# A change to a kernel

A Trainium2 kernel in raw Bass. Each change is traced through the code before it is run; then its result is given, and at the end why.

## The inputs

From the reference program:

~~~python
kernel_name = 'mk_sandwich_d2_jaxref_r8_d3a8d1'
~~~

The reference program's inputs, by name, type and shape:

~~~text
L0_attn_x: float32 [4, 512, 128]
L0_attn_norm_in_g: float32 [128]
L0_attn_norm_in_b: float32 [128]
L0_attn_Wqkv: float32 [6, 384, 128]
L0_attn_bqkv: float32 [6, 384]
L0_attn_Wo: float32 [6, 128, 128]
L0_attn_bo: float32 [6, 128]
L0_attn_ln1_g: float32 [6, 128]
L0_attn_ln1_b: float32 [6, 128]
L0_attn_ln2_g: float32 [6, 128]
L0_attn_ln2_b: float32 [6, 128]
L0_attn_W1: float32 [6, 512, 128]
L0_attn_b1: float32 [6, 512]
L0_attn_W2: float32 [6, 128, 512]
L0_attn_b2: float32 [6, 128]
L0_ffn_W_r: float32 [128, 128]
L0_ffn_W_k: float32 [128, 128]
L0_ffn_W_v: float32 [128, 128]
L0_ffn_mu_r: float32 [128]
L0_ffn_mu_k: float32 [128]
L1_attn_wq: float32 [128, 128]
L1_attn_wk: float32 [128, 128]
L1_attn_wv: float32 [128, 128]
L1_attn_wo: float32 [128, 128]
L1_attn_w_phase: float32 [128, 2]
L1_attn_carrier: float32 [16]
L1_attn_lock: float32 [16]
L1_attn_bandwidth: float32 [16]
L1_attn_active_mask: bool [16]
L1_ffn_W1: float32 [128, 32]
L1_ffn_b1: float32 [32]
L1_ffn_W2: float32 [32, 8]
L1_ffn_b2: float32 [8]
L1_ffn_Wa: float32 [8, 128, 512]
L1_ffn_Wb: float32 [8, 512, 128]
~~~

## The kernel

This version passes the check below. Parts that the changes do not touch are left out, as marked.

~~~python
from contextlib import ExitStack
import concourse.bass as bass
from concourse import mybir
P = 128
BATCH, SEQ = 4, 512
TILES = SEQ // P
HEADS, HEAD = 16, 8
GROUPS = 4
LANES = HEADS // GROUPS
PAIRS = HEADS // 2
LAYERS, HIDDEN = 6, 512
CHUNKS = HIDDEN // P
EXPERTS, ROUTER, TOP = 8, 32, 3
WINDOW = 125
# ... lines 15 to 19 left out
PARTS = 2
CONTRACT = MAXROW + PARTS
VW = HEAD + 1
EPS = 1e-5
# ... lines 24 to 29 stand in the diff
I32 = mybir.dt.int32
U32 = mybir.dt.uint32
# ... lines 32 to 37 left out
class Windowed:
    keys = TILES + 1
    fills = [[(0, 0, 256, 0), (1, 128, 256, 256)], [(2, 256, 256, 0), (3, 384, 256, 256)]]
    pieces = [[(0, 0, 128, 0), (1, 0, 256, 128), (2, 128, 128, 384)],
              [(2, 256, 128, 0), (3, 256, 256, 128), (4, 384, 128, 384)]]
# ... lines 43 to 48 stand in the diff
    pieces = [[(0, 0, 512, 0)], [(1, 128, 384, 0)], [(2, 256, 256, 0), (3, 384, 128, 256)]]
# ... lines 50 to 55 stand in the diff
        self.par = parity
        self.there = not isinstance(n, int) or 0 <= n < count
    def value(self, per, k):
        return self.n * per + k
def needed(value):
    return not isinstance(value, int) or value > 0
def count(eng, value):
    return value if isinstance(value, int) else eng.to_reg(value)
def attention(nc, env, geo, full, units, loop):
    NF, NQ = len(geo.fills), len(geo.pieces)
    PF, PQ = NF * HEADS, NQ * HEADS
    COUNT = units
    KT = geo.keys
    KW = KT * P
    K0 = KW - SEQ
    ident, identb = env["ident"], env["identb"]
    state = env["state"]
    source, result = env["source"], env["result"]
    with ExitStack() as ctx:
        def sb(name, shape, dt=F32):
            return ctx.enter_context(nc.sbuf_tensor(f"{geo.__name__}_{name}", shape, dt))
# ... lines 77 to 79 left out
        def sem(name):
            used.append(ctx.enter_context(nc.semaphore(f"{geo.__name__}_{name}")))
            return used[-1]
        wqk = sb("wqk", [P, 2 * P])
        wv = sb("wv", [P, P])
# ... lines 85 to 91 stand in the diff
        qparts, kparts = sb("qparts", [P, 3, SEQ], BF16), sb("kparts", [P, 3, KW], BF16)
        qpack = sb("qpack", [P, PAIRS, SEQ], BF16)
        kpack = sb("kpack", [P, PAIRS, KW], BF16)
        qz = sb("qz", [P, 2, HEADS, SEQ], BF16)
# ... lines 96 to 101 left out
        mrows = sb("mrows", [PARTS * HEADS // 2, SEQ], BF16)
# ... lines 103 to 106 left out
        ocat = sb("ocat", [P, SEQ])
        if full:
            w1, w2 = sb("w1", [P, HIDDEN]), sb("w2", [P, CHUNKS, P])
            dcols = sb("dcols", [P, DCOLS])
# ... lines 111 to 116 stand in the diff
        st_ps = [ps("st0"), ps("st1")]
# ... lines 118 to 124 stand in the diff
        v_proj, v_ready = sem("v_proj"), sem("v_ready")
        q_proj, k_proj = sem("q_proj"), sem("k_proj")
        q_bias, q_evac, k_evac = sem("q_bias"), sem("q_evac"), sem("k_evac")
        q_rest, k_rest, q_mid, k_mid = sem("q_rest"), sem("k_rest"), sem("q_mid"), sem("k_mid")
        q_lo, k_lo = sem("q_lo"), sem("k_lo")
# ... lines 130 to 132 left out
        mparts_turned, mrows_ready, max_loaded = sem("mparts_turned"), sem("mrows_ready"), sem("max_loaded")
        st_filled, exped, masked = sem("st_filled"), sem("exped"), sem("masked")
        summed, sums_ready = sem("summed"), sem("sums_ready")
        sums_turned, recip_ready, otok_ready = sem("sums_turned"), sem("recip_ready"), sem("otok_ready")
        otok_turned, ocat_ready, out_proj, y_ready = (sem("otok_turned"), sem("ocat_ready"), sem("out_proj"),
# ... lines 138 to 149 stand in the diff
            return vals[:, par, at:at + 32]
        def vview(par):
            return vals[:, par, 0:VALS].rearrange("p (t h c) -> p t h c", h=HEADS, c=VW)
        def layer(u):
            return u.n // BATCH
        def x_of(u):
            if isinstance(u.n, int):
                return source[:, u.n % BATCH, :]
            return source[:, bass.ds(u.n % BATCH, 1), :].rearrange("p a t -> p (a t)")
        def out_of(u):
            if isinstance(u.n, int):
                return result[:, u.n % BATCH, :]
# ... lines 162 to 168 stand in the diff
                body(k, k % 2)
# ... lines 170 to 183 stand in the diff
        def _(pe):
            def scores_t(c, h, q):
                at = h * NQ + q
# ... lines 187 to 193 left out
                for n, (kt, q0, nq, col) in enumerate(geo.pieces[q]):
                    mm = pe.matmul(st_ps[at % 2][:, col:col + nq], keys[0:CONTRACT, c.par, h // 2, kt * P:kt * P + P],
                                   qz[0:CONTRACT, c.par, h, q0:q0 + nq], start=True, stop=True)
                mm.then_inc(st_filled, 1)
            def scores(u, h, f):
                at = h * NF + f
                if needed(u.value(PF, at - 1)):
                    pe.wait_ge(maxed, u.value(PF, at - 1))
                if at == 0:
                    pe.wait_ge(heads_loaded, u.value(48, 48))
                for i, k0, nk, col in geo.fills[f]:
# ... lines 205 to 264 stand in the diff
                    if needed(d.value(2, 0)):
                        pe.wait_ge(z_ready, d.value(2, 0))
                if i == 0 and not full:
# ... lines 268 to 283 stand in the diff
            def turn_otok(d):
                pe.wait_ge(otok_ready, d.value(TILES, TILES))
                turn4(m0, lambda i: otok[:, i, :], otok_turned)
            def project_out(d):
                pe.wait_ge(ocat_ready, d.value(1, 1))
                pe.wait_ge(wd_loaded, (layer(d) + 1) * 16 * WD)
                pe.matmul(m1[:, :], wo[:, :], ocat[:, :], start=True, stop=True).then_inc(out_proj, 1)
            def turn_y(d, ln):
                pe.wait_ge(y_ready, d.value(2, ln + 1))
                if ln == 0:
                    pe.wait_ge(ocat_ready, d.value(1, 1))
# ... lines 295 to 373 stand in the diff
            def exponent(c, h, q):
                at = h * NQ + q
# ... lines 376 to 382 left out
            def copy_sums(u, g):
                act.wait_ge(summed, u.value(GROUPS, g + 1))
                if needed(u.value(TILES, 0)):
                    act.wait_ge(sums_turned, u.value(TILES, 0))
                act.copy(sums[:, g, :], sum_ps[:, :]).then_inc(sums_ready, 1)
            def evacuate_q(a):
                act.wait_ge(q_proj, a.value(1, 1))
                act.wait_ge(wa_loaded, (layer(a) + 1) * 16 * WA)
                if full:
                    act.mul(bqs[:, :], acols[:, BQ:BQ + 1], SCALE).then_inc(q_bias, 1)
                    act.wait_ge(q_bias, a.value(1, 1))
# ... lines 394 to 416 stand in the diff
                    act.wait_ge(out_proj, d.value(1, 0))
                act.copy(ocat[:, :], m0[:, :]).then_inc(ocat_ready, 1)
# ... lines 419 to 424 stand in the diff
                if ln == 0:
                    if needed(d.value(2, 0)):
                        act.wait_ge(y_ready, d.value(2, 0))
                    if needed(d.value(CHUNKS, 0)):
                        act.wait_ge(hid_proj, d.value(CHUNKS, 0))
                    act.wait_ge(wd_loaded, (layer(d) + 1) * 16 * WD)
                act.activation(xmid[:, :] if ln == 0 else out_of(d), (m0 if ln == 0 else m1)[:, :], ACT.Identity,
                               bias=dcols[:, shift:shift + 1], scale=dcols[:, gain:gain + 1]).then_inc(ln_ready, 1)
            def gelu(d):
                if needed(d.value(1, 0)):
                    act.wait_ge(ffn_proj, d.value(1, 0))
                for f in range(CHUNKS):
                    act.wait_ge(hid_proj, d.value(CHUNKS, f + 1))
                    act.activation(hid[:, f, :], (m1 if f % 2 else m0)[:, :], ACT.Gelu,
# ... lines 439 to 471 stand in the diff
            def maxima(u, h, f):
                at = count(dve, u.value(PF, h * NF + f + 1))
                dve.wait_ge(ready, READY)
                dve.wait_ge(filled, at)
                for n, (i, k0, nk, col) in enumerate(geo.fills[f]):
                    tt = dve.tensor_tensor_reduce(junk[:, h % 2 * TILES + i, 0:nk], fill_ps[(h * NF + f) % 2][:, col:col + nk],
                                                  env["mask"][:, env["mask"].shape[1] - nk:], 1.0, LOWEST,
                                                  ALU.add, ALU.max, mx[:, u.par, h, i:i + 1])
                tt.then_inc(maxed, 1)
            def parts(u, half):
# ... lines 482 to 524 left out
            def residual(d, ln):
# ... lines 526 to 532 left out
                else:
                    dve.wait_ge(ffn_proj, d.value(1, 1))
                    dve.scalar_tensor_tensor(out=y[:, 1, :], in0=m2[:, :], scalar=dcols[:, B2:B2 + 1], in1=xmid[:, :],
                                             op0=ALU.add, op1=ALU.add).then_inc(y_ready, 1)
            def normalise(d, ln):
                dve.wait_ge(y_turned, d.value(2, ln + 1))
# ... lines 539 to 570 stand in the diff
            if full:
                for par in range(2):
                    dve.memset(vview(par)[:, 1:, :, HEAD:VW], 1.0)
                    one = dve.tensor_scalar(vview(par)[:, 0, :, HEAD:VW], vview(par)[:, 0, :, HEAD:VW],
                                            env["last_row"][:, 0:1], None, ALU.add)
                one.then_inc(ready, 1)
            else:
# ... lines 578 to 620 stand in the diff
            def mask(c, h):
                g, j = divmod(h, LANES)
                at = count(pool, c.value(PQ, NQ * (h + 1)))
                pool.wait_ge(ready, READY)
# ... lines 625 to 640 left out
            def mask_first(c, g):
                at = count(pool, c.value(GROUPS * MASKS, g * MASKS + 2 * LANES))
                pool.wait_ge(ready, READY)
                pool.wait_ge(masked, at)
                first = WINDOW + 1
                late = probs[:, g % 2, :, :].rearrange("p j (t two q) -> p j t two q", two=2, q=P)[:, :, :, 1, first:]
# ... lines 647 to 687 stand in the diff
            w = env["weights"]
            def row(name, l):
                t = w[name]
                if isinstance(l, int):
# ... lines 692 to 697 left out
            def load_v(l):
                sp.dma_start(wv[:, :], row("wv", l)).then_inc(wv_loaded, 16)
                if full:
                    sp.dma_start(bvb[:, :], row("bvb", l)).then_inc(wv_loaded, 16)
            def load_d(l):
                sp.dma_start(wo[:, :], row("wo", l)).then_inc(wd_loaded, 16)
                if full:
# ... lines 705 to 725 stand in the diff
                sp.wait_ge(q_lo, at)
                if needed(a.value(48, 0)):
                    at = count(sp, a.value(48, 0))
                    sp.wait_ge(ready, READY)
# ... lines 730 to 752 left out
            def load_max(u, half):
# ... lines 754 to 756 left out
                sp.wait_ge(mrows_ready, at)
                sp.dma_start(qz[MAXROW:CONTRACT, u.par, H * half:H * (half + 1), :], mrows[:, :]).then_inc(max_loaded, 16)
            load_a(0)
            load_v(0)
# ... lines 761 to 797 stand in the diff
                    step(k, k % 4)
# ... lines 799 to 805 stand in the diff
        @block.gpsimd
# ... lines 807 to 809 left out
def rows_phase(nc, env, name, src, rounds, dest, after=None):
    stream, rows = env["stream"], env["rows"]
    ident = env["ident"]
    with ExitStack() as ctx:
        def sb(n, shape, dt=F32):
            return ctx.enter_context(nc.sbuf_tensor(f"{name}_{n}", shape, dt))
        used = []
        def sem(n):
            used.append(ctx.enter_context(nc.semaphore(f"{name}_{n}")))
            return used[-1]
        turned_out = [ctx.enter_context(nc.psum_tensor(f"{name}_out{b}", [P, 512], F32)) for b in range(BATCH)]
        turned_in = [ctx.enter_context(nc.psum_tensor(f"{name}_in{b}", [P, 512], F32)) for b in range(BATCH)]
        stats, mv = sb("stats", [P, BATCH * TILES, 6]), sb("mv", [P, BATCH * TILES, 2])
        veps, rstd = sb("veps", [P, BATCH * TILES]), sb("rstd", [P, BATCH * TILES])
        z = sb("z", [P, BATCH, TILES * P])
        src_turned, stats_ready, mv_ready = sem("src_turned"), sem("stats_ready"), sem("mv_ready")
        veps_ready, rstd_ready, scaled = sem("veps_ready"), sem("rstd_ready"), sem("scaled")
# ... lines 827 to 918 left out
        def sb(n, shape, dt=F32):
            return ctx.enter_context(nc.sbuf_tensor(f"mix_{n}", shape, dt))
        used = []
        def sem(n):
            used.append(ctx.enter_context(nc.semaphore(f"mix_{n}")))
            return used[-1]
# ... lines 925 to 929 left out
        r_proj, k_proj, v_proj = sem("r_proj"), sem("k_proj"), sem("v_proj")
# ... lines 931 to 976 left out
def gate_phase(nc, env, src):
    import math
    N = BATCH * TILES
    with ExitStack() as ctx:
        def sb(n, shape, dt=F32):
            return ctx.enter_context(nc.sbuf_tensor(f"gate_{n}", shape, dt))
        used = []
        def sem(n):
            used.append(ctx.enter_context(nc.semaphore(f"gate_{n}")))
            return used[-1]
        ph_ps = ctx.enter_context(nc.psum_tensor("gate_bank", [P, 512], F32))
        wph, active_int = env["w_phase"], env["active_int"]
        heads = env["head_rows"]
# ... lines 990 to 1071 left out
def experts_phase(nc, env, src, dest):
    with ExitStack() as ctx:
        def sb(n, shape, dt=F32):
            return ctx.enter_context(nc.sbuf_tensor(f"moe_{n}", shape, dt))
        used = []
        def sem(n):
            used.append(ctx.enter_context(nc.semaphore(f"moe_{n}")))
            return used[-1]
        jobs = [(b, r) for b in range(BATCH) for r in range(TOP)]
        hid_ps = [ctx.enter_context(nc.psum_tensor(f"moe_h{i}", [P, 512], F32)) for i in range(4)]
        z_ps = [ctx.enter_context(nc.psum_tensor(f"moe_z{i}", [P, 512], F32)) for i in range(2)]
        r_ps = ctx.enter_context(nc.psum_tensor("moe_r", [P, 512], F32))
        w1, w2, b1, b2, pick = (env[n] for n in ("rw1", "rw2", "rb1", "rb2", "pick"))
# ... lines 1085 to 1091 left out
        hid = sb("hid", [P, 2, CHUNKS, SEQ])
# ... lines 1093 to 1097 left out
        hid_proj, hid_ready, z_proj, z_added = sem("hid_proj"), sem("hid_ready"), sem("z_proj"), sem("z_added")
# ... lines 1099 to 1182 left out
        def sb(n, shape, dt=F32):
            return ctx.enter_context(nc.sbuf_tensor(n, shape, dt))
# ... lines 1185 to 1247 left out
    half = P // 2
    phase = np.arange(SEQ, dtype=np.float32)[:, None] / (
        np.float32(10000.0) ** (np.arange(half, dtype=np.float32) / np.float32(half - 1)))[None, :]
# ... lines 1251 to 1302 left out
~~~

## The check

Each version is built for the chip and then run in the instruction-level simulator with its race detector on. The run must end, and the outputs must be finite and agree with the reference within bounds. A version can fail by a data race, a semaphore race, a deadlock, NaN or inf, wrong values, a read of memory that it has not written, or a refusal by the build. The simulator fills memory that was never written with NaN and refuses most reads of bytes that still belong to an earlier tile.

## Change 1, to the kernel above

~~~diff
--- before.py
+++ after.py
@@ -24,6 +24,7 @@
 LOG_EPS = 1e-6
 NEG = -1e30
 LOWEST = -3.0e38
+SLOTS = HEADS
 SCALE = float(1.0 / HEAD ** 0.5)
 F32 = mybir.dt.float32
 BF16 = mybir.dt.bfloat16
@@ -43,6 +44,10 @@
     widths = [512, 512]
     values = [(0, 0, 0, 128), (1, 128, 0, 256), (2, 384, 128, 256), (3, 640, 256, 256), (4, 896, 384, 128)]
     width = 1024
+    split = 3
+    maxima = {4: (0,), 5: (1,), 6: (2,), 7: (3,), 8: (4,), 9: (5,), 10: (6, 7), 11: (8, 9), 12: (10, 11), 13: (12, 13),
+              14: (14,), 15: (15,)}
+    place = {2: "middle", 0: "last", 1: "last", 12: "last", 13: "last", 14: "last", 15: "last"}
 class Causal:
     keys = TILES
     fills = [[(0, 0, 128, 0), (1, 0, 256, 128)], [(2, 0, 384, 0)], [(3, 0, 512, 0)]]
@@ -50,6 +55,9 @@
     widths = [512, 384, 384]
     values = [(0, 0, 0, 512), (1, 512, 128, 384), (2, 896, 256, 256), (3, 1152, 384, 128)]
     width = 1280
+    split = 1
+    maxima = Windowed.maxima
+    place = {}
 class Unit:
     def __init__(self, n, parity, count, base=None):
         self.n = n
@@ -85,7 +93,7 @@
         acols = sb("acols", [P, 2])
         bvb = sb("bvb", [P, P])
         wo = sb("wo", [P, P])
-        xs = sb("xs", [P, SEQ])
+        xs = sb("xs", [P, 2, SEQ])
         bqs = sb("bqs", [P, 1])
         zeros = sb("zeros", [P, P])
         qf, kf = sb("qf", [P, SEQ]), sb("kf", [P, KW])
@@ -111,6 +119,7 @@
             y = sb("y", [P, 2, SEQ])
             stats, mv = sb("stats", [P, TILES, 6]), sb("mv", [P, TILES, 2])
             veps, rstd = sb("veps", [P, TILES]), sb("rstd", [P, TILES])
+            minus_mean, offset = sb("minus_mean", [P, TILES]), sb("offset", [P, TILES])
             ztok = sb("ztok", [P, TILES, P])
             xmid = sb("xmid", [P, SEQ])
             hid = env["rows"]
@@ -118,7 +127,6 @@
         fill_ps = [ps("fill0"), ps("fill1")]
         sum_ps = ps("sum")
         m0, m1, m2 = ps("m0"), ps("m1"), ps("m2")
-        m2b = m2[:, :].bitcast(BF16)
         ready = sem("ready")
         wa_loaded, wv_loaded, wd_loaded = sem("wa_loaded"), sem("wv_loaded"), sem("wd_loaded")
         x_loaded = sem("x_loaded")
@@ -138,12 +146,14 @@
                                                       sem("y_ready"))
         y_turned, stats_ready, mv_ready = sem("y_turned"), sem("stats_ready"), sem("mv_ready")
         veps_ready, rstd_ready, z_ready = sem("veps_ready"), sem("rstd_ready"), sem("z_ready")
+        offset_ready = sem("offset_ready")
         z_turned, ln_ready = sem("z_turned"), sem("ln_ready")
         hid_proj, hid_ready, ffn_proj = sem("hid_proj"), sem("hid_ready"), sem("ffn_proj")
         WA, WV, WD = (2, 2, 4) if full else (1, 1, 1)
-        READY = 6
+        READY = 8
         NLN = 2 if full else 1
         MASKS = 2 * LANES + 1 if full else 2 * LANES
+        KF = max(K0 - 1, 0)
         QD = KD = 16 * ROLES
         def vhead(par, kt, h):
             at = (kt * HEADS + h) * VW
@@ -162,7 +172,7 @@
             return result[:, bass.ds(u.n % BATCH, 1), :].rearrange("p a t -> p (a t)")
         def steps(eng, body):
             if loop is None:
-                for k in range(units + 3):
+                for k in range(units + LAST):
                     body(k, k % 2)
                 return
             for k in range(loop[0]):
@@ -170,14 +180,14 @@
             with eng.Fori(loop[0], loop[1], 2) as k:
                 body(k, 0)
                 body(k + 1, 1)
-            for k in range(loop[1], units + 3):
+            for k in range(loop[1], units + LAST):
                 body(k, k % 2)
         def stage_units(k, par):
-            return [Unit(k - s, (par - s) % 2, COUNT) for s in range(4)]
-        def max_unit(s, b, c):
-            return (b, s - 3) if s >= 3 else (c, HEADS - 3 + s)
-        def sum_unit(s, c, d):
-            return {5: (c, 0), 9: (c, 1), 13: (c, 2), 1: (d, 3)}.get(s)
+            return [Unit(k - s, (par - s) % 2, COUNT) for s in range(5)]
+        def sum_turn(s, c, d):
+            return {5: (c, 0, 0), 7: (c, 0, 1), 9: (c, 1, 0), 10: (c, 1, 1), 13: (c, 2, 0), 14: (c, 2, 1),
+                    1: (d, 3, 0), 2: (d, 3, 1)}.get(s)
+        LAST = 4 if full else 3
         ctx.callback(lambda: clear(nc, used))
         block = ctx.enter_context(nc.Block())
         @block.tensor
@@ -205,60 +215,61 @@
                     mm = pe.matmul(fill_ps[at % 2][:, col:col + nk], qz[0:MAXROW, u.par, h, i * P:i * P + P],
                                    keys[0:MAXROW, u.par, h // 2, k0:k0 + nk], start=True, stop=True)
                 mm.then_inc(filled, 1)
-            def weighted(u, g):
-                pe.wait_ge(masked, u.value(GROUPS * MASKS, MASKS * (g + 1)))
-                pe.wait_ge(v_ready, u.value(1, 1))
-                if needed(u.value(GROUPS, g)):
-                    pe.wait_ge(sums_ready, u.value(GROUPS, g))
+            def weighted(u, g, turn):
+                if turn == 0:
+                    pe.wait_ge(masked, u.value(GROUPS * MASKS, MASKS * (g + 1)))
+                    pe.wait_ge(v_ready, u.value(1, 1))
+                    if needed(u.value(GROUPS, g)):
+                        pe.wait_ge(sums_ready, u.value(GROUPS, g))
                 for n, (kt, col, q0, nq) in enumerate(geo.values):
+                    if (n >= geo.split) != (turn == 1):
+                        continue
                     for j in range(LANES):
                         mm = pe.matmul(sum_ps[32 * j:32 * j + 32, q0:q0 + nq], vhead(u.par, kt, LANES * g + j),
                                        probs[:, g % 2, j, col:col + nq], start=(n == 0),
                                        stop=True, skip_group_check=True)
-                mm.then_inc(summed, 1)
+                if turn == 1:
+                    mm.then_inc(summed, 1)
             def turn4(bank, src, done):
                 for i in range(TILES):
                     mm = pe.transpose(bank[:, i * P:(i + 1) * P], src(i), ident[:, :])
                 mm.then_inc(done, 1)
-            def project_v(b):
+            def project_v(b, c):
                 pe.wait_ge(wv_loaded, (layer(b) + 1) * 16 * WV)
-                pe.wait_ge(x_loaded, b.value(16, 16))
-                if needed(b.value(2, -1)):
-                    pe.wait_ge(mrows_ready, b.value(2, -1))
-                if full:
-                    if needed((b.n - 2) * 2):
-                        pe.wait_ge(y_ready, (b.n - 2) * 2)
+                pe.wait_ge(k_evac, b.value(2, 2))
+                if c.there:
+                    pe.wait_ge(mrows_ready, c.value(2, 2))
                 for i in range(TILES):
-                    mm = pe.matmul(m2[:, i * P:(i + 1) * P], xs[:, i * P:(i + 1) * P], wv[:, :], start=True, stop=True)
+                    mm = pe.matmul(m2[:, i * P:(i + 1) * P], xs[:, b.par, i * P:(i + 1) * P], wv[:, :],
+                                   start=True, stop=True)
                 mm.then_inc(v_proj, 1)
-            def turn_parts(u, half, b, d):
+            def turn_parts(u, half, b, d, e):
+                bank = (m1 if half == 0 else m2)[:, :].bitcast(BF16)
                 pe.wait_ge(mparts_ready, u.value(2, half + 1))
-                if needed(u.value(2, half)):
-                    pe.wait_ge(mrows_ready, u.value(2, half))
-                if b.there:
-                    pe.wait_ge(v_ready, b.value(1, 1))
-                if full and not half and d.there:
-                    pe.wait_ge(y_ready, d.value(2, 2))
+                if half == 1:
+                    if b.there:
+                        pe.wait_ge(k_evac, b.value(2, 2))
+                    if full and e.there:
+                        pe.wait_ge(y_ready, e.value(2, 2))
+                elif d.there and full:
+                    pe.wait_ge(hid_ready, d.value(CHUNKS, CHUNKS))
+                elif d.there:
+                    pe.wait_ge(y_ready, d.value(1, 1))
                 for i in range(TILES):
-                    mm = pe.transpose(m2b[0:PARTS * HEADS // 2, i * P:(i + 1) * P],
+                    mm = pe.transpose(bank[0:PARTS * HEADS // 2, i * P:(i + 1) * P],
                                       mparts[:, i, :, :].rearrange("p a h -> p (a h)"), identb[:, :])
                 mm.then_inc(mparts_turned, 1)
-            def project_qk(a, d, which):
+            def project_qk(a, b, which):
                 if which == 0:
                     pe.wait_ge(wa_loaded, (layer(a) + 1) * 16 * WA)
                     pe.wait_ge(x_loaded, a.value(16, 16))
-                    if needed(a.value(2, 0)):
-                        pe.wait_ge(k_evac, a.value(2, 0))
-                    if d.there:
-                        pe.wait_ge(y_ready, d.value(NLN, 1))
-                    if full and d.there:
-                        if needed(d.value(2, 0)):
-                            pe.wait_ge(ln_ready, d.value(2, 0))
+                    if b.there:
+                        pe.wait_ge(v_ready, b.value(1, 1))
                 else:
                     pe.wait_ge(q_evac, a.value(2, 2))
-                pe.matmul(m1[:, :], wqk[:, which * P:(which + 1) * P], xs[:, :], start=True, stop=True
+                pe.matmul(m2[:, :], wqk[:, which * P:(which + 1) * P], xs[:, a.par, :], start=True, stop=True
                           ).then_inc(q_proj if which == 0 else k_proj, 1)
-            def turn_sums(d, a, i):
+            def turn_sums(d, c, i):
                 bank = m1 if i % 2 else m0
                 pe.wait_ge(sums_ready, d.value(GROUPS, GROUPS))
                 if i == 0 and full:
@@ -268,16 +279,15 @@
                     if needed(d.value(1, 0)):
                         pe.wait_ge(ocat_ready, d.value(1, 0))
                 if i == 1:
-                    pe.wait_ge(k_evac, d.n * 2 + 6 if not isinstance(d.n, int) else min((d.n + 3), COUNT) * 2)
+                    if c.there:
+                        pe.wait_ge(mrows_ready, c.value(2, 1))
                     if full:
                         if needed(d.value(2, 0)):
                             pe.wait_ge(ln_ready, d.value(2, 0))
-                    else:
-                        if needed(d.value(1, 0)):
-                            pe.wait_ge(y_ready, d.value(1, 0))
+                    elif needed(d.value(1, 0)):
+                        pe.wait_ge(y_ready, d.value(1, 0))
                 if i >= 2:
-                    if needed(d.value(TILES, i - 1)):
-                        pe.wait_ge(otok_ready, d.value(TILES, i - 1))
+                    pe.wait_ge(otok_ready, d.value(TILES, i - 1))
                 for g in range(GROUPS):
                     mm = pe.transpose(bank[:, g * P:(g + 1) * P], sums[:, g, i * P:(i + 1) * P], ident[:, :])
                 mm.then_inc(sums_turned, 1)
@@ -295,79 +305,100 @@
                 else:
                     pe.wait_ge(hid_ready, d.value(CHUNKS, CHUNKS))
                 turn4(m0, lambda i: y[:, ln, i * P:(i + 1) * P], y_turned)
-            def turn_z(d, ln):
-                bank = m0 if ln == 0 else m1
-                pe.wait_ge(z_ready, d.value(2, ln + 1))
-                if ln == 1:
-                    pe.wait_ge(hid_ready, d.value(CHUNKS, CHUNKS))
-                turn4(bank, lambda i: ztok[:, i, :], z_turned)
-            def hidden(d, a):
-                pe.wait_ge(ln_ready, d.value(2, 1))
-                if a.there:
+            def turn_z(u, ln, c):
+                pe.wait_ge(z_ready, u.value(2, ln + 1))
+                if ln == 1 and c.there:
+                    pe.wait_ge(mrows_ready, c.value(2, 1))
+                turn4(m0 if ln == 0 else m1, lambda i: ztok[:, i, :], z_turned)
+            def hidden(d, f):
+                if f == 0:
+                    pe.wait_ge(ln_ready, d.value(2, 1))
+                if f >= 2:
+                    pe.wait_ge(hid_ready, d.value(CHUNKS, f - 1))
+                pe.matmul((m1 if f % 2 else m0)[:, :], w1[:, f * P:(f + 1) * P], xmid[:, :], start=True, stop=True
+                          ).then_inc(hid_proj, 1)
+            def second(d, f, a):
+                if f == 0 and a.there:
                     pe.wait_ge(k_evac, a.value(2, 2))
-                for f in range(CHUNKS):
-                    if f >= 2:
-                        if needed(d.value(CHUNKS, f - 1)):
-                            pe.wait_ge(hid_ready, d.value(CHUNKS, f - 1))
-                    pe.matmul((m1 if f % 2 else m0)[:, :], w1[:, f * P:(f + 1) * P], xmid[:, :], start=True, stop=True
-                              ).then_inc(hid_proj, 1)
-            def second(d, c, b):
-                if c.there:
-                    pe.wait_ge(mrows_ready, c.value(2, 2))
-                if b.there:
-                    pe.wait_ge(v_ready, b.value(1, 1))
-                for f in range(CHUNKS):
-                    pe.wait_ge(hid_ready, d.value(CHUNKS, f + 1))
-                    mm = pe.matmul(m2[:, :], w2[:, f, :], hid[:, f, :], start=(f == 0), stop=(f == CHUNKS - 1))
-                mm.then_inc(ffn_proj, 1)
+                pe.wait_ge(hid_ready, d.value(CHUNKS, f + 1))
+                mm = pe.matmul(m2[:, :], w2[:, f, :], hid[:, f, :], start=(f == 0), stop=(f == CHUNKS - 1))
+                if f == CHUNKS - 1:
+                    mm.then_inc(ffn_proj, 1)
             pe.wait_ge(ready, READY)
+            def first_part(s, a, b, c, d, e):
+                turn = sum_turn(s, c, d)
+                if turn and turn[0].there:
+                    weighted(*turn)
+                if not (full and d.there):
+                    return
+                if s == 11:
+                    hidden(d, 2)
+                if s == 12:
+                    second(d, 0, a)
+                    second(d, 1, a)
+                if s == 13:
+                    second(d, 3, a)
+            def second_part(s, a, b, c, d, e):
+                if s == 0 and e.there and full:
+                    turn_y(e, 1)
+                if s == 2 and e.there and full:
+                    turn_z(e, 1, c)
+                if s == 3:
+                    if d.there:
+                        turn_sums(d, c, 0)
+                        turn_sums(d, c, 1)
+                    if c.there:
+                        turn_parts(c, 1, b, d, e)
+                if s == 4:
+                    if d.there:
+                        turn_sums(d, c, 2)
+                        turn_sums(d, c, 3)
+                    if b.there:
+                        project_v(b, c)
+                if s == 5 and d.there:
+                    turn_otok(d)
+                if s == 6:
+                    if d.there:
+                        project_out(d)
+                    if a.there:
+                        project_qk(a, b, 0)
+                if s == 7 and d.there and full:
+                    turn_y(d, 0)
+                if s == 8 and a.there:
+                    project_qk(a, b, 1)
+                if s == 9 and d.there and full:
+                    turn_z(d, 0, c)
+                if s == 10 and d.there and full:
+                    hidden(d, 0)
+                    hidden(d, 1)
+                if s == 11 and d.there and full:
+                    hidden(d, 3)
+                if s == 12 and d.there and full:
+                    second(d, 2, a)
+                if s == 14 and b.there:
+                    turn_parts(b, 0, b, d, e)
             def step(k, par):
-                a, b, c, d = stage_units(k, par)
-                for s in range(HEADS):
-                    if c.there:
+                a, b, c, d, e = stage_units(k, par)
+                for s in range(SLOTS):
+                    place = geo.place.get(s, "first")
+                    heads = geo.maxima.get(s, ()) if b.there else ()
+                    if place == "first" and c.there:
                         for q in range(NQ):
                             scores_t(c, s, q)
-                    u, h = max_unit(s, b, c)
-                    if u.there:
+                    if heads:
                         for f in range(NF):
-                            scores(u, h, f)
-                    who = sum_unit(s, c, d)
-                    if who and who[0].there:
-                        weighted(*who)
-                    if s == 2 and b.there:
-                        project_v(b)
-                    if s == 3 and d.there:
-                        turn_sums(d, a, 0)
-                        turn_sums(d, a, 1)
-                    if s == 4:
-                        if d.there:
-                            turn_sums(d, a, 2)
-                            turn_sums(d, a, 3)
-                        if c.there:
-                            turn_parts(c, 1, b, d)
-                    if s == 5 and d.there:
-                        turn_otok(d)
-                    if s == 6 and d.there:
-                        project_out(d)
-                    if s == 7 and d.there and full:
-                        turn_y(d, 0)
-                    if s == 8 and a.there:
-                        project_qk(a, d, 0)
-                    if s == 9:
-                        if d.there and full:
-                            turn_z(d, 0)
-                        if a.there:
-                            project_qk(a, d, 1)
-                    if s == 10 and d.there and full:
-                        hidden(d, a)
-                    if s == 11 and d.there and full:
-                        second(d, c, b)
-                    if s == 12 and d.there and full:
-                        turn_y(d, 1)
-                    if s == 13 and b.there:
-                        turn_parts(b, 0, b, d)
-                    if s == 14 and d.there and full:
-                        turn_z(d, 1)
+                            scores(b, heads[0], f)
+                    first_part(s, a, b, c, d, e)
+                    if place == "middle" and c.there:
+                        for q in range(NQ):
+                            scores_t(c, s, q)
+                    if len(heads) > 1:
+                        for f in range(NF):
+                            scores(b, heads[1], f)
+                    second_part(s, a, b, c, d, e)
+                    if place == "last" and c.there:
+                        for q in range(NQ):
+                            scores_t(c, s, q)
             steps(pe, step)
         @block.scalar
         def _(act):
@@ -394,23 +425,24 @@
                 if needed(a.value(QD, 0)):
                     act.wait_ge(q_packed, a.value(QD, 0))
                 bias = bqs[:, 0:1] if full else 0.0
-                act.activation(qf[:, :], m1[:, :], ACT.Identity, bias=bias, scale=SCALE).then_inc(q_evac, 1)
-                act.activation(qparts[:, 0, :], m1[:, :], ACT.Identity, bias=bias, scale=SCALE).then_inc(q_evac, 1)
+                act.activation(qf[:, :], m2[:, :], ACT.Identity, bias=bias, scale=SCALE).then_inc(q_evac, 1)
+                act.activation(qparts[:, 0, :], m2[:, :], ACT.Identity, bias=bias, scale=SCALE).then_inc(q_evac, 1)
             def evacuate_k(a):
                 bias = acols[:, BK:BK + 1] if full else 0.0
                 act.wait_ge(k_proj, a.value(1, 1))
                 if needed(a.value(KD, 0)):
                     act.wait_ge(k_packed, a.value(KD, 0))
                 if full:
-                    act.activation(kf[:, 0:K0], zeros[:, 0:K0], ACT.Identity, bias=bias)
-                    act.activation(kparts[:, 0, 0:K0], zeros[:, 0:K0], ACT.Identity, bias=bias)
-                act.activation(kf[:, K0:KW], m1[:, :], ACT.Identity, bias=bias).then_inc(k_evac, 1)
-                act.activation(kparts[:, 0, K0:KW], m1[:, :], ACT.Identity, bias=bias).then_inc(k_evac, 1)
+                    act.activation(kf[:, K0 - 1:K0], zeros[:, 0:1], ACT.Identity, bias=bias)
+                    act.activation(kparts[:, 0, K0 - 1:K0], zeros[:, 0:1], ACT.Identity, bias=bias)
+                act.activation(kf[:, K0:KW], m2[:, :], ACT.Identity, bias=bias).then_inc(k_evac, 1)
+                act.activation(kparts[:, 0, K0:KW], m2[:, :], ACT.Identity, bias=bias).then_inc(k_evac, 1)
             def copy_parts(u, half):
                 act.wait_ge(mparts_turned, u.value(2, half + 1))
                 if needed(u.value(32, 16 * half)):
                     act.wait_ge(max_loaded, u.value(32, 16 * half))
-                act.copy(mrows[:, :], m2b[0:PARTS * HEADS // 2, 0:SEQ]).then_inc(mrows_ready, 1)
+                bank = (m1 if half == 0 else m2)[:, :].bitcast(BF16)
+                act.copy(mrows[:, :], bank[0:PARTS * HEADS // 2, 0:SEQ]).then_inc(mrows_ready, 1)
             def copy_heads(d):
                 act.wait_ge(otok_turned, d.value(1, 1))
                 if needed(d.value(1, 0)):
@@ -419,6 +451,14 @@
             def copy_out(d):
                 act.wait_ge(out_proj, d.value(1, 1))
                 act.copy(out_of(d), m1[:, :]).then_inc(y_ready, 1)
+            def scale_rows(u, ln):
+                act.wait_ge(offset_ready, u.value(2, ln + 1))
+                if needed(u.value(2, ln)):
+                    act.wait_ge(z_turned, u.value(2, ln))
+                for i in range(TILES):
+                    z = act.activation(ztok[:, i, :], m0[:, i * P:(i + 1) * P], ACT.Identity, bias=offset[:, i:i + 1],
+                                       scale=rstd[:, i:i + 1])
+                z.then_inc(z_ready, 1)
             def norm_out(d, ln):
                 act.wait_ge(z_turned, d.value(2, ln + 1))
                 gain, shift = (G1, H1) if ln == 0 else (G2, H2)
@@ -439,33 +479,38 @@
                                    bias=dcols[:, B1 + f:B1 + f + 1]).then_inc(hid_ready, 1)
             act.wait_ge(ready, READY)
             def step(k, par):
-                a, b, c, d = stage_units(k, par)
-                for s in range(HEADS):
+                a, b, c, d, e = stage_units(k, par)
+                for s in range(SLOTS):
+                    if s == 11 and d.there and full:
+                        gelu(d)
                     if c.there:
                         for q in range(NQ):
                             exponent(c, s, q)
-                    who = sum_unit(s, c, d)
-                    if who and who[0].there:
-                        copy_sums(*who)
-                    if s == 4 and c.there:
-                        copy_parts(c, 1)
+                    turn = sum_turn(s, c, d)
+                    if turn and turn[2] == 1 and turn[0].there:
+                        copy_sums(turn[0], turn[1])
+                    if s == 2 and e.there and full:
+                        scale_rows(e, 1)
+                    if s == 3:
+                        if c.there:
+                            copy_parts(c, 1)
+                        if e.there and full:
+                            norm_out(e, 1)
                     if s == 5 and d.there:
                         copy_heads(d)
                     if s == 6 and d.there and not full:
                         copy_out(d)
-                    if s == 8 and a.there:
+                    if s == 7 and a.there:
                         evacuate_q(a)
                     if s == 9:
                         if d.there and full:
-                            norm_out(d, 0)
+                            scale_rows(d, 0)
                         if a.there:
                             evacuate_k(a)
                     if s == 10 and d.there and full:
-                        gelu(d)
-                    if s == 13 and b.there:
+                        norm_out(d, 0)
+                    if s == 14 and b.there:
                         copy_parts(b, 0)
-                    if s == 14 and d.there and full:
-                        norm_out(d, 1)
             steps(act, step)
         @block.vector
         def _(dve):
@@ -539,32 +584,26 @@
                 for i in range(TILES):
                     bn = dve.bn_stats(stats[:, i, :], m0[:, i * P:(i + 1) * P])
                 bn.then_inc(stats_ready, 1)
-                at = count(dve, d.value(2, ln + 1))
+                at, before = count(dve, d.value(2, ln + 1)), count(dve, d.value(2, ln))
                 dve.wait_ge(ready, READY)
                 dve.wait_ge(stats_ready, at)
-                if needed(d.value(2, ln)):
-                    dve.wait_ge(veps_ready, d.value(2, ln))
+                if needed(before):
+                    dve.wait_ge(offset_ready, before)
                 for i in range(TILES):
                     bn = dve.bn_aggr(mv[:, i, :], stats[:, i, :])
                 bn.then_inc(mv_ready, 1)
-            def scale_rows(d, ln):
-                dve.wait_ge(rstd_ready, d.value(2, ln + 1))
-                if needed(d.value(2, ln)):
-                    dve.wait_ge(z_turned, d.value(2, ln))
-                for i in range(TILES):
-                    z = dve.tensor_scalar(ztok[:, i, :], m0[:, i * P:(i + 1) * P], mv[:, i, 0:1], rstd[:, i:i + 1],
-                                          ALU.subtract, ALU.mult)
-                z.then_inc(z_ready, 1)
             def rests(a, which):
                 if which == 0:
                     dve.wait_ge(q_evac, a.value(2, 2))
                     dve.tensor_tensor(qf[:, :], qf[:, :], qparts[:, 0, :], ALU.subtract).then_inc(q_rest, 1)
                 else:
                     dve.wait_ge(k_evac, a.value(2, 2))
-                    dve.tensor_tensor(kf[:, :], kf[:, :], kparts[:, 0, :], ALU.subtract).then_inc(k_rest, 1)
+                    dve.tensor_tensor(kf[:, KF:], kf[:, KF:], kparts[:, 0, KF:], ALU.subtract).then_inc(k_rest, 1)
             dve.memset(qz[:, 0, :, :], 0.0).then_inc(ready, 1)
             dve.memset(keys[MAXROW:CONTRACT, :, :, :], 1.0).then_inc(ready, 1)
             dve.memset(zeros[:, :], 0.0).then_inc(ready, 1)
+            dve.memset(kf[:, :], 0.0).then_inc(ready, 1)
+            dve.memset(kparts[:, :, :], 0.0).then_inc(ready, 1)
             dve.memset(vals[:, :, :], 0.0).then_inc(ready, 1)
             if needed(READY - 1):
                 dve.wait_ge(ready, READY - 1)
@@ -578,43 +617,36 @@
                 dve.memset(zeros[:, 0:1], 0.0).then_inc(ready, 1)
             dve.wait_ge(ready, READY)
             def step(k, par):
-                a, b, c, d = stage_units(k, par)
-                for s in range(HEADS):
-                    u, h = max_unit(s, b, c)
-                    if u.there:
-                        for f in range(NF):
-                            maxima(u, h, f)
-                    if s == 2:
-                        if c.there:
-                            parts(c, 1)
-                        if b.there:
-                            take_values(b)
+                a, b, c, d, e = stage_units(k, par)
+                for s in range(SLOTS):
+                    if s == 0 and e.there and full:
+                        residual(e, 1)
+                    if s == 1 and e.there and full:
+                        normalise(e, 1)
+                    if s == 7 and d.there and full:
+                        residual(d, 0)
+                    if s == 8 and d.there and full:
+                        normalise(d, 0)
+                    if b.there:
+                        for h in geo.maxima.get(s, ()):
+                            for f in range(NF):
+                                maxima(b, h, f)
+                    if s == 2 and c.there:
+                        parts(c, 1)
                     if s == 3 and d.there:
                         normalise_heads(d, 0)
                         normalise_heads(d, 1)
                     if s == 4 and d.there:
                         normalise_heads(d, 2)
                         normalise_heads(d, 3)
-                    if s == 6 and d.there and full:
-                        residual(d, 0)
-                    if s == 7 and d.there and full:
-                        normalise(d, 0)
-                    if s == 8:
-                        if d.there and full:
-                            scale_rows(d, 0)
-                        if a.there:
-                            rests(a, 0)
-                    if s == 9 and a.there:
+                    if s == 5 and b.there:
+                        take_values(b)
+                    if s == 7 and a.there:
+                        rests(a, 0)
+                    if s == 10 and a.there:
                         rests(a, 1)
-                    if s == 11:
-                        if b.there:
-                            parts(b, 0)
-                        if d.there and full:
-                            residual(d, 1)
-                    if s == 12 and d.there and full:
-                        normalise(d, 1)
-                    if s == 13 and d.there and full:
-                        scale_rows(d, 1)
+                    if s == 12 and b.there:
+                        parts(b, 0)
             steps(dve, step)
         @block.gpsimd
         def _(pool):
@@ -647,41 +679,45 @@
                 pool.affine_select(out=late, in_=late, compare_op=ALU.is_ge, fill=0.0, base=WINDOW - first,
                                    pattern=[[0, LANES], [0, TILES], [-1, P - first]], channel_multiplier=1
                                    ).then_inc(masked, 1)
-            def root(d, ln):
-                at = count(pool, d.value(2, ln + 1))
+            def root(u, ln):
+                at, before = count(pool, u.value(2, ln + 1)), count(pool, u.value(2, ln))
                 pool.wait_ge(ready, READY)
                 pool.wait_ge(mv_ready, at)
-                if needed(d.value(2, ln)):
-                    pool.wait_ge(z_ready, d.value(2, ln))
+                if needed(before):
+                    pool.wait_ge(z_ready, before)
                 pool.tensor_scalar(veps[:, :], mv[:, :, 1], EPS, None, ALU.add).then_inc(veps_ready, 1)
-                pool.wait_ge(veps_ready, d.value(2, ln + 1))
+                pool.tensor_scalar(minus_mean[:, :], mv[:, :, 0], -1.0, None, ALU.mult).then_inc(veps_ready, 1)
+                pool.wait_ge(veps_ready, u.value(4, 2 * ln + 1))
                 pool.tensor_tensor(rstd[:, :], veps[:, :], env["minus_half"][:, 0:TILES], ALU.pow
                                    ).then_inc(rstd_ready, 1)
-            def lower_parts(a, rest, parts, rest_ready, mid, low):
+                pool.wait_ge(veps_ready, u.value(4, 2 * ln + 2))
+                pool.wait_ge(rstd_ready, u.value(2, ln + 1))
+                pool.tensor_tensor(offset[:, :], minus_mean[:, :], rstd[:, :], ALU.mult).then_inc(offset_ready, 1)
+            def lower_parts(a, first, rest, parts, rest_ready, mid, low):
                 at = count(pool, a.value(1, 1))
                 pool.wait_ge(ready, READY)
                 pool.wait_ge(rest_ready, at)
-                pool.tensor_copy(parts[:, 1, :], rest[:, :]).then_inc(mid, 1)
+                pool.tensor_copy(parts[:, 1, first:], rest[:, first:]).then_inc(mid, 1)
                 at = count(pool, a.value(1, 1))
                 pool.wait_ge(ready, READY)
                 pool.wait_ge(mid, at)
-                pool.tensor_tensor(parts[:, 2, :], rest[:, :], parts[:, 1, :], ALU.subtract).then_inc(low, 1)
+                pool.tensor_tensor(parts[:, 2, first:], rest[:, first:], parts[:, 1, first:], ALU.subtract).then_inc(low, 1)
             pool.memset(qz[:, 1, :, :], 0.0).then_inc(ready, 1)
             def step(k, par):
-                a, b, c, d = stage_units(k, par)
-                for s in range(HEADS):
+                a, b, c, d, e = stage_units(k, par)
+                for s in range(SLOTS):
+                    if s == 1 and e.there and full:
+                        root(e, 1)
+                    if s == 8 and d.there and full:
+                        root(d, 0)
                     if c.there:
                         mask(c, s)
                         if full and s % LANES == LANES - 1:
                             mask_first(c, s // LANES)
-                    if s == 7 and d.there and full:
-                        root(d, 0)
-                    if s == 9 and a.there:
-                        lower_parts(a, qf, qparts, q_rest, q_mid, q_lo)
-                    if s == 10 and a.there:
-                        lower_parts(a, kf, kparts, k_rest, k_mid, k_lo)
-                    if s == 12 and d.there and full:
-                        root(d, 1)
+                    if s == 8 and a.there:
+                        lower_parts(a, 0, qf, qparts, q_rest, q_mid, q_lo)
+                    if s == 11 and a.there:
+                        lower_parts(a, KF, kf, kparts, k_rest, k_mid, k_lo)
             steps(pool, step)
         @block.sync
         def _(sp):
@@ -705,21 +741,20 @@
                     sp.dma_start(dcols[:, :], row("dcols", l)).then_inc(wd_loaded, 16)
                     sp.dma_start(w1[:, :], row("w1", l)).then_inc(wd_loaded, 16)
                     sp.dma_start(w2[:, :, :].rearrange("p f c -> p (f c)"), row("w2", l)).then_inc(wd_loaded, 16)
-            def load_x(a, b):
+            def load_x(a):
                 if full:
                     if needed((a.n - BATCH + 1) * 2):
                         at = count(sp, (a.n - BATCH + 1) * 2)
                         sp.wait_ge(ready, READY)
                         sp.wait_ge(ln_ready, at)
-                if needed(a.value(1, 0)):
-                    at = count(sp, a.value(1, 0))
-                    sp.wait_ge(ready, READY)
-                    sp.wait_ge(k_proj, at)
-                if needed(a.value(1, 0)):
-                    at = count(sp, a.value(1, 0))
+                if needed(a.n - 1):
+                    at = count(sp, a.n - 1)
                     sp.wait_ge(ready, READY)
                     sp.wait_ge(v_proj, at)
-                sp.dma_start(xs[:, :], x_of(a)).then_inc(x_loaded, 16)
+                if isinstance(a.n, int):
+                    sp.dma_start(xs[:, a.par, :], x_of(a)).then_inc(x_loaded, 16)
+                else:
+                    sp.dma_start(xs[:, a.par:a.par + 1, :], source[:, bass.ds(a.n % BATCH, 1), :]).then_inc(x_loaded, 16)
             def pack(a):
                 at = count(sp, a.value(1, 1))
                 sp.wait_ge(ready, READY)
@@ -761,37 +796,35 @@
             load_d(0)
             sp.wait_ge(ready, READY)
             def step(k, phase):
-                a, b, c, d = stage_units(k, phase % 2)
+                a, b, c, d, e = stage_units(k, phase % 2)
+                new = full and not (isinstance(k, int) and k < 4)
                 if b.there:
                     spread(b)
-                if full and phase == 0 and a.there and not (isinstance(k, int) and k == 0):
-                    if needed(a.value(2, 0)):
-                        at = count(sp, a.value(2, 0))
-                        sp.wait_ge(ready, READY)
-                        sp.wait_ge(k_evac, at)
+                if new and phase == 0 and a.there:
+                    at = count(sp, a.value(2, 0))
+                    sp.wait_ge(ready, READY)
+                    sp.wait_ge(k_evac, at)
                     load_a(layer(a))
+                if new and phase == 3 and d.there:
+                    at = count(sp, d.value(2, 0))
+                    sp.wait_ge(ready, READY)
+                    sp.wait_ge(ln_ready, at)
+                    load_d(layer(d))
                 if a.there:
-                    load_x(a, b)
-                if full and phase == 0 and a.there and not (isinstance(k, int) and k == 0):
-                    if needed(a.value(1, 0)):
-                        at = count(sp, a.value(1, 0))
-                        sp.wait_ge(ready, READY)
-                        sp.wait_ge(v_ready, at)
-                    load_v(layer(a))
-                if full and phase == 3 and d.there and not (isinstance(d.n, int) and d.n == 0):
-                    if needed(d.value(2, 0)):
-                        at = count(sp, d.value(2, 0))
-                        sp.wait_ge(ready, READY)
-                        sp.wait_ge(ln_ready, at)
-                    load_d(layer(d))
+                    load_x(a)
                 if c.there:
                     load_max(c, 1)
+                if new and phase == 0 and a.there:
+                    at = count(sp, a.value(1, 0))
+                    sp.wait_ge(ready, READY)
+                    sp.wait_ge(v_ready, at)
+                    load_v(layer(a))
                 if a.there:
                     pack(a)
                 if b.there:
                     load_max(b, 0)
             if loop is None:
-                for k in range(units + 3):
+                for k in range(units + LAST):
                     step(k, k % 4)
             else:
                 for k in range(loop[0]):
@@ -799,7 +832,7 @@
                 with sp.Fori(loop[0], loop[1], 4) as k:
                     for n in range(4):
                         step(k + n, n)
-                for k in range(loop[1], units + 3):
+                for k in range(loop[1], units + LAST):
                     step(k, k % 4)
 def clear(nc, semaphores):
     with nc.Block() as block:
~~~

### Trace

1. The diff, in order.
- `SLOTS`, `split`, `maxima`, `place`: schedule tables for heads and for the two-turn `weighted`.
- `xs` becomes `[P, 2, SEQ]`; `minus_mean` and `offset` are new; the view `m2b` goes.
- `offset_ready` is new, `READY` is 8, `KF` is new, `LAST` is 4 when full, and units run to stage e.
- PE: `weighted` is split; q, k and v projections use m2; `turn_parts` uses m1 or m2; `turn_sums`, `turn_z`, `hidden` and `second` get new waits or slots.
- ACT: q and k are evacuated from m2, `scale_rows` moves here, `norm_out(e, 1)` is in slot 3.
- DVE: extra memsets, new slots. Pool: `offset` is computed, `lower_parts` takes a first column.
- SP: `load_x` is double-buffered, loads are reordered.

2. Does `READY = 8` match its increments? DVE gives qz, keys, zeros, kf, kparts, vals: 6. Pool's qz memset gives 1, so `READY - 1 = 7` is met. The ones write or the zeros memset then gives 8. It closes.

3. Are the new bytes written before they are read? kf and kparts are zeroed whole; the ACT writes cover column K0-1 (full) and K0 onward; the rest and lower parts begin at KF = max(K0-1, 0). `minus_mean` and `offset` are written by Pool, with these waits: `veps_ready` 4n+2ln+1 before the pow, 4n+2ln+2 and `rstd_ready` before the multiply. `scale_rows` waits on `offset_ready`. These operands are all in SBUF, so the Pool instructions touch no PSUM.

4. Can xs be overwritten early? Unit n reuses the half of n-2, and `load_x` waits `v_proj >= n-1`, which means that unit n-2's value projection is done. PE projects q and k of a unit before v of it. This closes.

5. Is sum_ps accumulated correctly over two turns? For the windowed geometry, n = 0..2 go in turn 0 and n = 3, 4 in turn 1; `start` is set only at n = 0, for each j in its own 32-partition quadrant. The next group's turn 0 waits on `sums_ready`. The matmuls between the turns use other banks. In the causal geometry, turn 0 holds n = 0, covering all 512 columns. Closed.

6. m2 hand-offs: `turn_parts(c,1)` waits `k_evac` of b, `project_v(b)` waits `mrows_ready` 2c+2, `project_qk(a,0)` waits `v_ready` of b, k waits `q_evac`, and `second(d,0)` waits `k_evac` of a. Each previous reader is awaited.

7. m0 and m1 in the full variant, slots 0 to 3. `turn_y(e,1)` writes m0; `scale_rows(e,1)` reads it on ACT in slot 2; `turn_z(e,1,c)` writes m1; `norm_out(e,1)` reads m1. `turn_sums(d,c,0)` writes m0 after `z_ready >= 2*d.n`, which is unit e's second. `turn_sums(d,c,1)` writes m1 after

`if needed(d.value(2, 0)): pe.wait_ge(ln_ready, d.value(2, 0))`

With e = d-1, `ln_ready >= 2*d.n` needs `norm_out(e,1)` itself, the only source of `ln_ready` being `norm_out`. No race there.

8. When does ACT reach that `norm_out(e,1)`, against PE's order? PE in slot 3:

`turn_sums(d, c, 0)`, `turn_sums(d, c, 1)`, then `turn_parts(c, 1, b, d, e)`.

ACT in slot 3:

`copy_parts(c, 1)`, then `norm_out(e, 1)`.

`copy_parts` begins with `act.wait_ge(mparts_turned, u.value(2, half + 1))`. That semaphore is raised only by `turn_parts`.

9. Numbers at k = 4: a=4, b=3, c=2, d=1, e=0. `turn_parts` so far: unit 0 half 0 (step 1), unit 0 half 1 and unit 1 half 0 (step 2), unit 1 half 1 and unit 2 half 0 (step 3): 5. `ln_ready` so far: `norm_out(d=0, 0)` in step 3, slot 10: 1.
- PE in `turn_sums(1, 2, 1)` waits `ln_ready >= 2`. The remaining increment is `norm_out(e=0, 1)`.
- ACT stands before it in `copy_parts(2, 1)`, waiting `mparts_turned >= 6`.
- The sixth increment comes from `turn_parts(2, 1)`, issued on PE after the stopped `turn_sums`.

10. Can either side pass the other? ACT is strict FIFO as the Trainium skill states, and its wait precedes `norm_out` in the stream. For PE the skill allows only weight loads to be pulled ahead; matmuls keep program order, and a transpose is a matmul. So neither wait is released. Does the condition hold at this k? `full` makes `LAST` 4 and e exist, and `d.n = 1` makes `needed(2)` true. Had the loop already begun at k = 4, the symbolic value also makes `needed` true, with the same 2*d.n. The cycle is real on every schedule.

11. Earlier steps: at k = 3, d = 0 gives `needed(0)` false and e is not there, so PE passes. `turn_sums` i = 1 also waits `mrows_ready >= 2*c.n+1`, met by half 0 in the preceding step. SP at k = 4 waits in `load_x` for `ln_ready >= 2` as well, so it joins the stop without causing it.

12. Remaining places. `load_d` in phase 3 waits `ln_ready` of e before replacing dcols, and `load_v` comes after `load_max(c,1)`; both fit the slots. SBUF growth is about 2 KiB for xs plus small columns; the total cannot be formed from what is printed. In the non-full variant, `turn_sums` i = 1 waits `y_ready` of the preceding unit, raised by `copy_out` in an earlier step, so the cycle belongs to the full variant alone.

13. Weighing: the accesses traced are ordered, and the one certain fault is the circular wait between PE's `turn_sums(d,c,1)` and ACT's `copy_parts(c,1)`, first met in step 4 of the full attention. The forecast is a hang.

Verdict before the run: it deadlocks (chance of passing: 4 in 100).

### Result

The version deadlocked.

~~~text
DeadlockException: Deadlock detected!
simulate(): machine quiescent with 17 timeline(s) still parked — deadlock:
  Core 0: ACT waits for PE, PE waits for ACT.
  The program has branches, so an instruction said to be still to come may never run.
  Core 0: ACT is stuck at I-3503 (RegisterAlu, just before kernel.py:445): Windowed_mparts_turned (Sem138) is 5 and must be >= 6. PE I-1338 (Matmult, kernel.py:259) would add 1, but comes 10 instructions after I-1320, whe
~~~

## Trying a fix

Steps 8 to 10 found this: ACT's Windowed_mparts_turned, 5 of 6, is copy_parts(2, 1); PE I-1338 is turn_parts(2, 1), behind I-1320, where the message is cut. The repair must issue norm_out(e, 1) before copy_parts(c, 1), keeping PE's m1 guard.

~~~diff
--- before.py
+++ after.py
@@ -493,8 +493,8 @@
                         scale_rows(e, 1)
                     if s == 3:
+                        if e.there and full:
+                            norm_out(e, 1)
                         if c.there:
                             copy_parts(c, 1)
-                        if e.there and full:
-                            norm_out(e, 1)
                     if s == 5 and d.there:
                         copy_heads(d)
~~~

norm_out(e, 1) needs only turn_z(e, 1, c), which PE issues in slot 2, so ln_ready reaches 2 and turn_sums then turn_parts can follow. copy_parts reads m2 and norm_out reads m1, so the swap adds no hazard, count or space. The new risk is what the stop hid: the late slots of step 4, the looped steps and the reloads. The printed waits there appear acyclic, but left-out lines keep some doubt. Chance of passing: 82 in 100.

The patched version passed the check.

The run confirms that issuing `norm_out(e, 1)` first ends the circular wait and that nothing it hid fails the check; the patched version was not run on a chip. The patch cures the fault, removes no wait, and gives up only the attempted order, in which the copy could go first. By the printed waits, moving PE's `turn_parts(c, 1, b, d, e)` ahead of `turn_sums(d, c, 1)` would also break the cycle, so the swap on ACT is one repair and not, as the try's "must" has it, the only one; no run tried the other.

## Why change 1 failed

The rule comes from the code: two in-order streams may not order the same pair oppositely, each wait standing ahead of the increment that the other needs.

Before the change, the same `ln_ready` wait was safe because `norm_out(d, 1)` ran in slot 14 of the preceding step.

A chip would hang too (not run): the Trainium skill's hang page names unsatisfiable semaphore waits as a cause.

The trace in hindsight. Steps 8 to 10 decided it, and they hold: step 8 set PE's slot 3 against ACT's, and step 9 counted both semaphores. One remark in step 10 is wrong, and the cycle does not rest on it: `stage_units` builds e in both variants, and `full` guards only the calls made on it.

Recounted: `READY` is 6 + 1 + 1 = 8, and `load_x` at a = 4 waits (4 - 4 + 1) * 2 = 2.

Step 6 rests partly on the unprinted body of `take_values`, which likely raises `v_ready`. The stopped run left later accesses untested; the patched version, which differs only in the order of the two ACT calls, ran through them and passed.

To carry over. When work is moved between slots of several in-order engine streams, list each engine's waits and increments in issue order, within a slot and across slots. From each wait, go to the increment that it needs, and from there to the waits that stand ahead of that increment on its own engine; no such chain, over two engines or more, may lead back to the wait at which it began.
